# A change to a kernel

A Trainium2 kernel in raw Bass. Each change is traced through the code before it is run; then its result is given, and at the end why.

## The inputs

From the reference program:

~~~python
kernel_name = 'mk_gnn_preln_d2_gnn_r8_14eea4'
~~~

The reference program's inputs, by name, type and shape:

~~~text
x: float32 [12500, 32]
src: int32 [400000]
dst: int32 [400000]
edge_attr_32: float32 [400000, 32]
edge_attr_4: float32 [400000, 4]
edge_weight: float32 [400000]
L1_gnn_W1: float32 [32, 64]
L1_gnn_b1: float32 [64]
L1_gnn_W2: float32 [64, 256]
L1_gnn_b2: float32 [256]
L1_gnn_si_w0: float32 [8, 8]
L1_gnn_si_w1: float32 [8, 8]
~~~

## The kernel

This version passes the check below. Parts that the changes do not touch are left out, as marked.

~~~python
from contextlib import ExitStack
import concourse.bass as bass
from concourse import mybir
P = 128
G = 5
SUP = G * P
HALF = SUP // 2
WIN = 32
R0 = 6
R1 = 6
MUL = 8
D = 4 * MUL
HID = 64
BLK = MUL * MUL
WN = 4 * BLK
PC = 5 * MUL
C110 = 3 ** -0.5
PEG = 3
GB = 8
GT = G - 1
JG = 4
EPS = 1e-5
# ... lines 23 to 25 left out
ALU = mybir.AluOpType
ACT = mybir.ActivationFunctionType
AX = mybir.AxisListType.X
def largest_divisor(n, most):
    return max(k for k in range(1, most + 1) if n % k == 0)
def gnn_two_layers(nc, x, src_t, src_pe, dst_flat, dst_t, ew_t, sh_t, ft, w1_2, b1_2, w2_aug, si_mat, iota,
                   rows, ident, stacked, out):
    N = x.shape[0]
    S = src_t.shape[0]
    T = S * G
    NP = largest_divisor(N, 125)
    J = N // NP
    GR = J // JG
    GU = largest_divisor(GR, 5)
    CH = GR // GU
    SPP = largest_divisor(S, 125)
    SK = S // SPP
    NWIN = -(-N // WIN)
    AW = NWIN * WIN + WIN
    NC = -(-N // (GB * P))
    KD = NC * GB * D
    assert NC * D <= 512
    assert J % JG == 0 and S // R0 >= 2 and GU >= 2
    def uses(r):
        return S // R0 + (1 if r < S % R0 else 0)
    def before(b, r, k):
        return b + (r - k) // R0, (r - k) % R0
    with ExitStack() as ctx:
        def sb(name, shape, dt=F32):
            return ctx.enter_context(nc.sbuf_tensor(name, shape, dt))
        def psum(name, shape):
            return ctx.enter_context(nc.psum_tensor(name, shape, F32))
        def sem(name):
            return ctx.enter_context(nc.semaphore(name))
        def sems(name, ring):
            return [sem(f"{name}{r}") for r in range(ring)]
        h0_dram = nc.dram_tensor("h0_table", [N, D], F32).ap()
        h1_dram = nc.dram_tensor("h1_table", [N, D], F32).ap()
        base_dram = nc.dram_tensor("base_table", [S], I32).ap()
        key_dram = nc.dram_tensor("key_table", [S, 1, P], F32).ap()
        span_dram = nc.dram_tensor("span_table", [S], I32).ap()
        w_ps = psum("w_ps", [P, 2, 3, 512])
        hp_ps = psum("hp_ps", [P, 512])
        sc_ps = psum("sc_ps", [P, 512])
        wts_ps = [w_ps[:, q].rearrange("p k n -> p (k n)")[:, 0:G * WN].rearrange("p (g n) -> p g n", g=G)
                  for q in range(2)]
        sums_ps = sc_ps[:, 0:MUL * PC]
        sums_i = sums_ps.rearrange("p (i c) -> p i c", i=MUL)
        total1_ps = [w_ps[0:D, q, 2, 256:256 + WIN] for q in range(2)]
        fold_ps = w_ps[:].rearrange("p q k n -> p (q k) n")
        total0_ps = [fold_ps[0:D, PEG + q, 0:WIN] for q in range(2)]
        iota_ps, rows_ps = hp_ps[:, 0:WIN], hp_ps[:, WIN:WIN + GB]
        acc = sb("acc", [D, AW])
        x_sb = sb("x_sb", [NP, J * D])
        big = sb("big", [P, max(J * D, KD)])
# ... lines 81 to 87 left out
        rel_sb = sb("rel_sb", [P, T])
# ... lines 89 to 97 left out
        stacked_sb = sb("stacked_sb", [P, WIN])
        reduced_sb = sb("reduced_sb", [P, 2, MUL, 4])
        one_sb = sb("one_sb", [P, 1])
        w1_sb = sb("w1_sb", [P, P])
        b1_sb = sb("b1_sb", [P, 1])
        w2_sb = sb("w2_sb", [P, WN])
        si_raw, si_sb = sb("si_raw", [JG * D, JG * D]), sb("si_sb", [JG * D, JG * D])
        idx = sb("idx", [P, R0, G], I32)
        ew_sb = sb("ew_sb", [P, R0, G])
        z = sb("z", [P, R0, G, D])
        onehot = sb("onehot", [P, R0, G, WIN])
        ft_sb = sb("ft_sb", [P, R1, HALF])
        sh_sb = sb("sh_sb", [P, R1, G, 4])
        hid = sb("hid", [P, 2, SUP])
        coef = sb("coef", [P, 2, G, MUL, 5])
        near = sb("near", [P, G, WIN])
        vsh = sb("vsh", [P, G, MUL, 3])
# ... lines 115 to 129 left out
        x_in, dst_in, dstt_in, const_in, part_in = (
            sem(n) for n in ("x_in", "dst_in", "dstt_in", "const_in", "part_in"))
        key_cut, key_out, consts_ready = sem("key_cut"), sem("key_out"), sem("consts_ready")
        reduced, table_ready, tab_out, tab_in, rel_ready = (
            sem(n) for n in ("reduced", "table_ready", "tab_out", "tab_in", "rel_ready"))
        cleared, ones_set = sem("cleared"), sem("ones_set")
        norm_step, var_step, var_ready, std_ready, h_ready, h_out = (
            sem(n) for n in ("norm_step", "var_step", "var_ready", "std_ready", "h_ready", "h_out"))
        act_staged, pool_staged, folded, added = ([sem(f"{n}{layer}") for layer in (0, 1)] for n in (
            "act_staged", "pool_staged", "folded", "added"))
        res_out = sem("res_out")
        si_scaled, feat_staged, turned, turned_copied, si_done, si_added = (
            sem(n) for n in ("si_scaled", "feat_staged", "turned", "turned_copied", "si_done", "si_added"))
# ... lines 143 to 149 left out
        idx1_in, z1_in, sh_in, ft_in = (sems(n, R1) for n in ("idx1_in", "z1_in", "sh_in", "ft_in"))
        hidpre_ready, hid_ready, wts_ready, wts_used = (
            sem(n) for n in ("hidpre_ready", "hid_ready", "wts_ready", "wts_used"))
        coef_ready, hot1_ready, near_ready = (sem(n) for n in ("coef_ready", "hot1_ready", "near_ready"))
        prod_step, msg1_ready, sum1_ready, sum1_reduced, acc1_done = (
            sem(n) for n in ("prod_step", "msg1_ready", "sum1_ready", "sum1_reduced", "acc1_done"))
        def supertiles(eng, ring, body, lag=0):
            full = S // ring
            for s in range(ring):
                body(0, s, s)
            with eng.Fori(1, full) as b:
                for r in range(ring):
                    body(b, r, None)
            for s in range(full * ring, S + lag):
                body(s // ring, s % ring, s)
        def groups(eng, body):
            for k in range(GU):
                body(k, k, True, 0)
            if GR > GU:
                with eng.Fori(1, GR // GU) as g:
                    for k in range(GU):
                        body(g * GU + k, k, False, g)
# ... lines 172 to 187 left out
        def _(sp):
            sp.dma_start(x_sb[:], x.rearrange("(p j) d -> p (j d)", p=NP)).then_inc(x_in, 16)
            sp.dma_start(key_part[:], src_pe.rearrange("(p k) e -> p (k e)", p=SPP)).then_inc(part_in, 16)
            sp.dma_start(dst_sb[:],
                         dst_flat.rearrange("(p e) -> p e", p=SPP)).then_inc(dst_in, 16)
            sp.dma_start(rel_sb[:].bitcast(I32), dst_t).then_inc(dstt_in, 16)
            for to, of in ((iota_sb, iota), (rows_sb, rows), (id_sb, ident), (stacked_sb, stacked), (w1_sb, w1_2), (b1_sb, b1_2),
                           (w2_sb, w2_aug), (si_raw, si_mat)):
                sp.dma_start(to[:], of).then_inc(const_in, 16)
            def store_features(turn, dram):
                for c in range(CH):
                    sp.wait_ge(h_ready, turn * CH + c + 1)
                    cols = slice(c * J // CH * D, (c + 1) * J // CH * D)
                    sp.dma_start(dram.rearrange("(p j) d -> p (j d)", p=NP)[:, cols], big[0:NP, cols]).then_inc(h_out, 16)
            sp.wait_ge(key_cut, 2)
            sp.dma_start(key_dram.rearrange("(p k) a e -> p (k a e)", p=SPP), key_low[:]).then_inc(key_out, 16)
# ... lines 204 to 251 left out
            def wide_loads(layer, loads):
                with if_wide(sp):
                    with sp.Fori(0, S) as n:
                        sp.wait_ge(wide_free[layer], n + 1)
                        for to, of in loads:
                            sp.dma_start(to, of[n]).then_inc(wide_in[layer], 16)
                    sp.wait_ge(wide_free[layer], S + 1)
            wide_loads(0, [(idx[:, 0, :], src_t), (ew_sb[:, 0, :], ew_t)])
            store_features(1, h1_dram)
            def load1(b, r, s):
# ... lines 262 to 264 left out
                else:
                    sp.wait_ge(z1_in[r], b * 16 * G)
                sp.dma_start(idx[:, r, :], src_t[n]).then_inc(idx1_in[r], 16)
                if s is None or s >= R1:
                    sp.wait_ge(hidpre_ready, n - R1 + 1)
                sp.dma_start(ft_sb[0:2 * D, r, :], ft[n]).then_inc(ft_in[r], 16)
                if s is None or s >= R1:
                    sp.wait_ge(msg1_ready, n - R1 + 1)
                sp.dma_start(sh_sb[:, r].rearrange("p g c -> p (g c)"), sh_t[n]).then_inc(sh_in[r], 16)
            supertiles(sp, R1, load1)
            wide_loads(1, [(idx[:, 0, :], src_t), (ft_sb[0:2 * D, 0, :], ft), (sh_sb[:, 0].rearrange("p g c -> p (g c)"), sh_t)])
            sp.wait_ge(added[1], GR)
            sp.dma_start(out.rearrange("(p j) d -> p (j d)", p=NP), x_sb[:]).then_inc(res_out, 16)
            sp.wait_ge(res_out, 16)
        @block.gpsimd
        def _(pool):
            pool.memset(acc[:], 0.0).then_inc(cleared, 1)
            pool.wait_ge(cleared, 1)
            pool.memset(ft_sb[2 * D:], 0.0).then_inc(cleared, 1)
            pool.wait_ge(cleared, 2)
            pool.memset(hid[HID:], 0.0).then_inc(cleared, 1)
            pool.wait_ge(cleared, 3)
            pool.memset(hid[HID:HID + 1], 1.0).then_inc(ones_set, 1)
            pool.wait_ge(ones_set, 1)
            pool.memset(one_sb[:], 1.0).then_inc(ones_set, 1)
            def gathers(ring, rows, idx_in, z_in, used, tiles):
                def gather(b, r, s):
                    n = b * ring + r
                    pool.wait_ge(idx_in[r], (b + 1) * 16)
                    if s is None or s >= ring:
                        pool.nop(nofuse=True)
                        pool.wait_ge(used, n - ring + 1)
                    pool.nop(nofuse=True)
                    for u in range(tiles):
                        pool.indirect_dma_start(
                            z[:, r, u, :], None, rows,
                            bass.IndirectOffsetOnAxis(ap=idx[:, r, u:u + 1], axis=0)).then_inc(z_in[r], 16)
                return gather
            pool.wait_ge(ones_set, 2)
            pool.nop(nofuse=True)
            pool.wait_ge(h_out, 16 * CH)
            pool.memset(table[:, N // P * D:KD], 0.0).then_inc(table_padded, 1)
            supertiles(pool, R0, gathers(R0, h0_dram, idx0_in, z0_in, sum0_ready, GT))
            def wide_gathers(layer, rows, loads):
                with if_wide(pool):
                    with pool.Fori(0, S) as n:
                        pool.wait_ge(wide_in[layer], (n + 1) * 16 * loads)
                        pool.nop(nofuse=True)
                        for u in range(G):
                            pool.indirect_dma_start(
                                z[:, 0, u, :], None, rows,
                                bass.IndirectOffsetOnAxis(ap=idx[:, 0, u:u + 1], axis=0)).then_inc(wide_z[layer], 16)
            wide_gathers(0, h0_dram, 2)
            def pool_stages(layer):
                pool.wait_ge((acc0_done, acc1_done)[layer], S)
                with if_wide(pool):
                    pool.wait_ge(wide_free[layer], S + 1)
                def stage_share(n, k, first, g):
                    if not first:
                        pool.wait_ge(folded[layer], n - GU + 1)
                        pool.nop(nofuse=True)
                    stage_columns(pool.tensor_copy, n, k, (3,), pool_staged[layer])
                groups(pool, stage_share)
            pool_stages(0)
            pool.wait_ge(folded[0], GR)
            pool.memset(acc[:], 0.0).then_inc(cleared, 1)
            pool.wait_ge(h_out, 32 * CH)
            pool.nop(nofuse=True)
            supertiles(pool, R1, gathers(R1, h1_dram, idx1_in, z1_in, msg1_ready, G))
            wide_gathers(1, h1_dram, 3)
            pool_stages(1)
        @block.scalar
        def _(act):
            act.wait_ge(var_ready, 1)
            nc.scalar.activation(st_std[:], st_eps[:], ACT.Sqrt).then_inc(std_ready, 1)
            act.wait_ge(const_in, 16 * 8)
            nc.scalar.activation(si_sb[:], si_raw[:], ACT.Copy, scale=MUL ** -0.5).then_inc(si_scaled, 1)
            w2_110 = w2_sb[:].rearrange("p (i c) -> p i c", i=MUL)[:, :, 0:MUL]
            nc.scalar.activation(w2_110, w2_110, ACT.Copy, scale=C110)
            nc.scalar.activation(iota_ps, iota_sb[:], ACT.Copy).then_inc(consts_ready, 1)
            nc.scalar.activation(rows_ps, rows_sb[:], ACT.Copy).then_inc(consts_ready, 1)
            act.wait_ge(table_in, 16 * (4 + (N % P > 0)))
            for t in range(2):
                for h, half in enumerate(table_halves):
                    if t > 0:
                        act.wait_ge(split_dve, h + 1)
                    nc.scalar.activation(flat_parts[:, t, half], table[:, half], ACT.Copy).then_inc(split_act, 1)
            def weigh(b, r, s):
                n = b * R0 + r
# ... lines 354 to 384 left out
            def copy_turned(n, k):
                act.wait_ge(turned, n + 1)
                nc.scalar.activation(stage[:, k], fold_ps[:, k, 0:NP], ACT.Copy
                                     ).then_inc(turned_copied, 1)
            def si_copies(n, k, first, g):
                stage_feat(n, k, first, g)
                if not first or k >= 1:
                    copy_turned(n - 1, (k - 1) % GU)
            groups(act, si_copies)
            copy_turned(GR - 1, GU - 1)
            def relu_halves(q):
                nc.scalar.activation(hid[0:HID, q, 0:HALF], hp_ps[0:HID, 0:HALF], ACT.Relu, bias=b1_sb[0:HID])
                nc.scalar.activation(hid[0:HID, q, HALF:SUP], hp_ps[HID:P, 0:HALF], ACT.Relu,
                                     bias=b1_sb[HID:P]).then_inc(hid_ready, 1)
            def scale_rows(n, r, q):
                for u in range(G):
                    last = nc.scalar.activation(coef[:, q, u, :, 1:5], z[:, r, u, :].rearrange("p (i c) -> p i c", c=4),
                                                ACT.Copy, scale=sh_sb[:, r, u, 0:1])
                last.then_inc(coef_ready, 1)
            def relu(b, r, s):
                n = b * R1 + r
                q = r % 2
                if s == 0:
                    act.wait_ge(ones_set, 2)
                act.wait_ge(hidpre_ready, n + 1)
                if s is None or s >= 2:
                    act.wait_ge(wts_ready, n - 1)
                relu_halves(q)
                if s is None or s >= 1:
                    act.wait_ge(hot1_ready, n)
                for u in range(G):
                    last = nc.scalar.activation(near[:, u, :], iota_sb[:], ACT.Abs, scale=-1.0,
                                                bias=rel_sb[:, bass.ds(n * G + u, 1)])
                last.then_inc(near_ready, 1)
                act.wait_ge(z1_in[r], (b + 1) * 16 * G)
                act.wait_ge(sh_in[r], (b + 1) * 16)
                if s is None or s >= 2:
                    act.wait_ge(wts_used, n - 1)
                scale_rows(n, r, q)
                act.wait_ge(near_ready, n + 1)
                nc.scalar.activation(onehot[:, r], near[:], ACT.Relu, scale=-1.0, bias=one_sb[:]).then_inc(hot1_ready, 1)
            supertiles(act, R1, relu)
            act.wait_ge(acc1_done, S)
            with if_wide(act):
                with act.Fori(0, S) as n:
                    act.wait_ge(hidpre_ready, n + S + 1)
                    act.nop(nofuse=True)
                    relu_halves(0)
                    act.wait_ge(wide_z[1], (n + 1) * 16 * G)
                    act.nop(nofuse=True)
                    act.wait_ge(wide_in[1], (n + 1) * 48)
# ... lines 436 to 440 left out
        def _(pe):
# ... lines 442 to 464 left out
            supertiles(pe, R0, sum0, lag=4)
            def wide_sums(layer, before, sums):
                with if_wide(pe):
                    with pe.Fori(0, S) as n:
# ... lines 469 to 476 left out
                                   start=(u == 0), stop=(u == G - 1))
                return mm
            wide_sums(0, lambda n: None, wide_sums0)
            pe.wait_ge(const_in, 16 * 8)
            def folds(layer):
                def fold(n, k, first, g):
                    pe.wait_ge(act_staged[layer], n + 1)
                    pe.wait_ge(pool_staged[layer], n + 1)
# ... lines 485 to 490 left out
            pe.wait_ge(si_scaled, 1)
            pe.wait_ge(ones_set, 2)
            def self_interaction(n, k):
                pe.wait_ge(turned_copied, n + 1)
                pe.matmul(fold_ps[0:NP, k, P:2 * P], stage[:, k], si_sb[:],
                          start=True, stop=True).then_inc(si_done, 1)
            def turn(n, k, first, g):
                pe.wait_ge(feat_staged, n + 1)
                if first:
                    pe.wait_ge(added[0], GR)
                else:
                    pe.wait_ge(si_added, n - GU + 1)
                pe.transpose(fold_ps[:, k, 0:NP], feat[0:NP, k], id_sb[0:NP, 0:NP]).then_inc(turned, 1)
                if not first or k >= 1:
                    self_interaction(n - 1, (k - 1) % GU)
            groups(pe, turn)
            self_interaction(GR - 1, GU - 1)
            def hidden(r):
                return pe.matmul(hp_ps[:, 0:HALF], w1_sb[:], ft_sb[:, r, :], start=True, stop=True)
            def weights(q, meanwhile=lambda: None):
                for u in (4, 0, 1, 2, 3):
                    if u == 3:
                        meanwhile()
                    mm = pe.matmul(wts_ps[q][:, u, :], hid[:, q, u * P:(u + 1) * P], w2_sb[:],
                                   start=True, stop=True)
                return mm
            def window_sums(r, v):
                quarter = MUL * PC // 4
                def columns(u):
                    return prod[:, v, u].rearrange("p i c -> p (i c)")
                def part(k):
                    return slice(k * WIN, (k + 1) * WIN)
                for u in range(G - 1):
                    pe.matmul(sums_ps[part(u), :], onehot[:, r, u, :], columns(u), start=True, stop=False)
                for u in range(G):
                    pe.matmul(sums_i[part(u % 4), 0, 2 * MUL:PC], onehot[:, r, u, :], tail[:, v, u, :],
                              start=False, stop=False)
                for k in range(4):
                    cols = slice(k * quarter, (k + 1) * quarter)
                    mm = pe.matmul(sums_ps[part(k), cols], onehot[:, r, G - 1, :], columns(G - 1)[:, cols],
                                   start=False, stop=True)
                return mm
            def fold_sums(k, q):
                return pe.matmul(total1_ps[q], reduced_sb[:, k].rearrange("p o c -> p (o c)"), stacked_sb[:],
                                 start=True, stop=True)
            def edge_layer(b, r, s):
                n = b * R1 + r
                q = (r - 1) % 2
                if s is None or s < S:
                    pe.wait_ge(ft_in[r], (b + 1) * 16)
                    if s is None or s >= 1:
                        pe.wait_ge(hid_ready, n)
                    hidden(r).then_inc(hidpre_ready, 1)
                if s == 1:
                    pe.wait_ge(si_added, GR)
                if s is None or 1 <= s <= S:
                    pe.wait_ge(hid_ready, n)
                if s is None or 3 <= s <= S + 2:
                    pe.wait_ge(wts_used, n - 2)
                if s is not None and s >= S + 3:
                    pe.wait_ge(acc1_done, n - 7)
                def total():
                    if s is None or s >= 6:
                        pe.wait_ge(sum1_reduced, n - 5)
                        return fold_sums(r % 2, q)
                if s is None or 1 <= s <= S:
                    weights(q, total).then_inc(wts_ready, 1)
                elif s > S:
                    total().then_inc(wts_ready, 1)
                if s is None or 3 <= s <= S + 2:
                    v = (r - 3) % R1
                    pe.wait_ge(msg1_ready, n - 2)
                    pe.wait_ge(hot1_ready, n - 2)
                    if s is None or s >= 4:
                        pe.wait_ge(sum1_reduced, n - 3)
                    window_sums(v, v % 3).then_inc(sum1_ready, 1)
            supertiles(pe, R1, edge_layer, lag=6)
            def wide_weights(n):
                pe.wait_ge(wide_in[1], (n + 1) * 48)
                pe.nop(nofuse=True)
                hidden(0).then_inc(hidpre_ready, 1)
                pe.wait_ge(hid_ready, n + S + 1)
                pe.nop(nofuse=True)
                weights(0).then_inc(wts_ready, 1)
            def wide_sums1(turn):
                window_sums(0, 0).then_inc(wide_partial, 1)
# ... lines 577 to 582 left out
        def _(dve):
            def view(t):
                return t[0:NP, 0:J * D].rearrange("p (j d) -> p j d", d=D)
            def centre(first, count, step, ready, at):
                def columns(t):
                    return view(t)[:, bass.ds(first, count), :]
# ... lines 589 to 626 left out
            nc.vector.tensor_copy(least_i[:], least[:]).then_inc(table_ready, 1)
            nc.vector.tensor_tensor(span_i[:], most[:], least[:], ALU.subtract).then_inc(table_ready, 1)
            dve.wait_ge(dstt_in, 16)
            dve.wait_ge(tab_in, 48)
            nc.vector.tensor_tensor(rel_sb[:].rearrange("p (s g) -> p s g", g=G),
                                    rel_sb[:].bitcast(I32).rearrange("p (s g) -> p s g", g=G),
                                    base_bc[:].unsqueeze(2).to_broadcast([P, S, G]),
                                    ALU.subtract).then_inc(rel_ready, 1)
            nc.vector.tensor_reduce(span_max[:], span_row[:], AX, ALU.max).then_inc(span_ready, 1)
            dve.wait_ge(rel_ready, 1)
            dve.wait_ge(const_in, 16 * 8)
            for t in range(2):
                for h, half in enumerate(table_halves):
                    dve.wait_ge(split_act, t * 2 + h + 1)
                    rest = flat_parts[:, 2, half] if t else table[:, half]
                    nc.vector.tensor_tensor(rest, table[:, half], flat_parts[:, t, half], ALU.subtract
                                            ).then_inc(split_dve, 1)
            def tile_columns(t, n):
                return t[:, bass.ds(n * G, G)]
            def one_hots(n, r, slots):
                return nc.vector.tensor_tensor(
                    onehot[:, r], slots.unsqueeze(1).to_broadcast([P, G, WIN]),
                    tile_columns(rel_sb, n).unsqueeze(2).to_broadcast([P, G, WIN]), ALU.is_equal)
            def first_column(n):
                return dve.value_load(base_row[0:1, bass.ds(n, 1)], min_val=0, max_val=N - 1)
            def take_sums(n, s, base, done, total_ps):
                if s is None or s >= 1:
                    dve.wait_ge(done, n)
                at = acc[:, bass.ds(base, WIN)]
                nc.vector.tensor_tensor(at, at, total_ps, ALU.add).then_inc(done, 1)
            def make_pick(n, b, r, s):
                k = r % PEG
                dve.wait_ge(keys_in[k], (b * (R0 // PEG) + r // PEG + 1) * 16)
                if s is None or s >= PEG:
                    dve.wait_ge(picked, n - PEG + 1)
# ... lines 662 to 681 left out
            def layer0(b, r, s):
# ... lines 683 to 685 left out
                if s is None or s < S:
                    make_pick(n, b, r, s)
                if s is None or 3 <= s <= S + 2:
                    bv, v = before(b, r, 3)
                    one_hots(n - 3, v, iota_ps)
                    select_group(n - 3, bv, v)
                if s is None or s >= 5:
                    if s == 5:
                        dve.wait_ge(cleared, 1)
                    base = first_column(n - 5)
                    dve.wait_ge(sum0_ready, n - 4)
                    take_sums(n - 5, None if s is None else s - 5, base, acc0_done, total0_ps[(r - 5) % 2])
            supertiles(dve, R0, layer0, lag=5)
            def wide_supertiles(layer, before, last_add, total_ps, between=lambda turn: None):
                free, stepped, hot, summed = wide_free[layer], wide_step[layer], wide_hot[layer], wide_sum[layer]
                added = wide_added[layer]
# ... lines 702 to 755 left out
            STEPS = 4
            def reduce_sums(k):
                nc.vector.tensor_reduce(reduced_sb[:, k, :, 0],
                                        sums_i[:, :, 0:2 * MUL].rearrange("p i (b o) -> p o i b", b=2),
                                        mybir.AxisListType.XY, ALU.add)
                return nc.vector.tensor_reduce(reduced_sb[:, k, :, 1:4].rearrange("p o m -> p m o"),
                                               sums_i[:, :, 2 * MUL:PC].rearrange("p i (m o) -> p m o i", m=3),
                                               AX, ALU.add)
            def products(n, r, q, v, ready, take, reduce):
                def step(i):
                    dve.wait_ge(prod_step, n * STEPS + i)
                wts = w_ps[:, q].rearrange("p k n -> p (k n)")[:, 0:G * WN].rearrange("p (e c) -> p e c", c=4 * MUL)
                cf = coef[:, q].rearrange("p g i c -> p (g i) c")
                pr = prod[:, v].rearrange("p g i c -> p (g i) c")
                z_g = z[:, r].rearrange("p g (i c) -> p g i c", c=4)
                z_s = z[:, r].rearrange("p g (i c) -> p (g i) c", c=4)[:, :, 0:1]
                sh1 = sh_sb[:, r, :, 1:4]
                nc.vector.tensor_tensor(vsh[:], z_g[:, :, :, 1:4], sh1.unsqueeze(2).to_broadcast([P, G, MUL, 3]),
                                        ALU.mult).then_inc(prod_step, 1)
                step(1)
                nc.vector.tensor_reduce(cf[:, :, 0], vsh[:].rearrange("p g i m -> p (g i) m"), AX, ALU.add
                                        ).then_inc(prod_step, 1)
                dve.wait_ge(wts_ready, ready)
                nc.vector.tensor_tensor(p011[:].rearrange("p g i o -> p (g i) o"), wts[:, :, 2 * MUL:3 * MUL],
                                        z_s.to_broadcast([P, G * MUL, MUL]), ALU.mult).then_inc(prod_step, 1)
                take()
                dve.wait_ge(coef_ready, n + 1)
                nc.vector.tensor_tensor(pr[:, :, 2 * MUL:PC].rearrange("p e (m o) -> p e m o", m=3),
                                        wts[:, :, 3 * MUL:4 * MUL].unsqueeze(2).to_broadcast([P, G * MUL, 3, MUL]),
                                        cf[:, :, 2:5].unsqueeze(3).to_broadcast([P, G * MUL, 3, MUL]), ALU.mult)
                step(2)
                nc.vector.tensor_tensor(pr[:, :, 0:2 * MUL].rearrange("p e (b o) -> p e b o", b=2),
                                        wts[:, :, 0:2 * MUL].rearrange("p e (b o) -> p e b o", b=2),
                                        cf[:, :, 0:2].unsqueeze(3).to_broadcast([P, G * MUL, 2, MUL]), ALU.mult
                                        ).then_inc(wts_used, 1)
                step(3)
                nc.vector.tensor_reduce(t011[:], p011[:].rearrange("p g i o -> p g o i"), AX, ALU.add
                                        ).then_inc(prod_step, 1)
                reduce()
                step(4)
                nc.vector.tensor_tensor(tail[:, v].rearrange("p g (m o) -> p g m o", m=3),
                                        t011[:].unsqueeze(2).to_broadcast([P, G, 3, MUL]),
                                        sh1.unsqueeze(3).to_broadcast([P, G, 3, MUL]), ALU.mult).then_inc(msg1_ready, 1)
            def layer1(b, r, s):
                n = b * R1 + r
                q = r % 2
                if s == 5:
                    dve.wait_ge(cleared, 4)
                base = first_column(n - 5) if s is None or s >= 5 else None
                def take():
                    if base is not None:
                        take_sums(n - 5, None if s is None else s - 5, base, acc1_done, total1_ps[q])
                def reduce():
                    if s is None or 3 <= s <= S + 2:
                        dve.wait_ge(sum1_ready, n - 2)
                        reduce_sums((r - 3) % 2).then_inc(sum1_reduced, 1)
                if s is None or s < S:
                    dve.wait_ge(z1_in[r], (b + 1) * 16 * G)
                    dve.wait_ge(sh_in[r], (b + 1) * 16)
                    products(n, r, q, r % 3, n + 1, take, reduce)
                else:
                    dve.wait_ge(wts_ready, n + 1)
                    take()
                    reduce()
            supertiles(dve, R1, layer1, lag=5)
            def wide_messages1(n):
                dve.wait_ge(wide_in[1], (n + 1) * 48)
                products(n + S, 0, 0, 0, n + S + 6, lambda: None, lambda: None)
            def wide_reduce(turn):
                dve.wait_ge(wide_partial, turn + 1)
                dve.nop(nofuse=True)
                reduce_sums(0).then_inc(wide_reduced, 1)
            wide_supertiles(1, wide_messages1, acc1_done, total1_ps[0], wide_reduce)
            groups(dve, lambda n, k, first, g: add_folded(1, n, k))
def kernel(**inputs):
# ... lines 831 to 834 left out
    N, E = a["x"].shape[0], a["src"].shape[0]
    S = E // SUP
    assert S * SUP == E
    w1 = a["L1_gnn_W1"]
    w1_2 = np.zeros((P, P), w1.dtype)
    w1_2[:D, :HID], w1_2[D:2 * D, HID:] = w1, w1
    b1_2 = np.concatenate([a["L1_gnn_b1"], a["L1_gnn_b1"]])[:, None]
    w2 = np.concatenate([a["L1_gnn_W2"], a["L1_gnn_b2"][None]]).reshape(HID + 1, 4, BLK)
    w2_aug = np.zeros((P, WN), w2.dtype)
    w2_aug[:HID + 1] = w2[:, [3, 0, 1, 2]].reshape(HID + 1, 4, MUL, MUL).transpose(0, 2, 1, 3).reshape(HID + 1, WN)
    si_mat = np.zeros((JG, D, JG, D), w1.dtype)
    for j in range(JG):
        si_mat[j, 0::4, j, 0::4] = a["L1_gnn_si_w0"]
# ... lines 848 to 850 left out
    stacked = np.tile(alpha * np.eye(WIN, dtype=np.float32), (P // WIN, 1))
    order = np.concatenate([np.arange(MUL)[:, None], MUL + np.arange(3 * MUL).reshape(MUL, 3)], axis=1).reshape(D)
    arrays = {
# ... lines 854 to 857 left out
        "dst_t": a["dst"].reshape(S * G, P).T,
        "ew_t": a["edge_weight"].reshape(S, G, P).transpose(0, 2, 1),
        "sh_t": a["edge_attr_4"].reshape(S, G, P, 4).transpose(0, 2, 1, 3).reshape(S, P, G * 4),
        "ft": a["edge_attr_32"].reshape(S, 2, HALF, D).transpose(0, 1, 3, 2).reshape(S, 2 * D, HALF),
        "w1_2": w1_2, "b1_2": b1_2, "w2_aug": w2_aug, "si_mat": si_mat.reshape(JG * D, JG * D),
        "iota": np.tile(np.arange(WIN, dtype=np.float32), (P, 1)),
        "rows": np.arange(GB * P, dtype=np.float32).reshape(GB, P).T,
        "ident": np.eye(P, dtype=np.float32),
        "stacked": stacked,
    }
    nc = bacc.Bacc("TRN2", target_bir_lowering=False, num_devices=1)
    sent, args = {}, []
    for name, v in arrays.items():
        v = np.ascontiguousarray(v)
        sent[f"in_{name}"] = v
        args.append(nc.dram_tensor(f"in_{name}", v.shape, mybir.dt.from_np(v.dtype), kind="ExternalInput").ap())
    args.append(nc.dram_tensor("out_0", (N, D), F32, kind="ExternalOutput").ap())
# ... lines 875 to 878 left out
~~~

## The check

Each version is built for the chip and then run in the instruction-level simulator with its race detector on. The run must end, and the outputs must be finite and agree with the reference within bounds. A version can fail by a data race, a semaphore race, a deadlock, NaN or inf, wrong values, a read of memory that it has not written, or a refusal by the build. The simulator fills memory that was never written with NaN and refuses most reads of bytes that still belong to an earlier tile. The race detector takes semaphore waits and drains, with what follows from them, as order. Queue order serves between TensorE's matmuls and transposes, except in the row-tile case below; on another engine it does not order a compute instruction's write after an earlier compute instruction's read, whatever the distance. It also counts as data races, when nothing orders them, two engines on one PSUM bank and 32-partition quadrant, reads included; two matmuls from different row tiles of one tiling mode into one bank and quadrant; and two Pool instructions in which different Q7 cores both read or both write the same 16 partitions, the cores being counted from each operand's start partition. A wait on an engine's compute instruction covers its earlier compute instructions. Most reads of SBUF or PSUM bytes last written under another tensor's name are refused, padding included.

## Change 1, to the kernel above

~~~diff
--- before.py
+++ after.py
@@ -28,8 +28,8 @@
 AX = mybir.AxisListType.X
 def largest_divisor(n, most):
     return max(k for k in range(1, most + 1) if n % k == 0)
-def gnn_two_layers(nc, x, src_t, src_pe, dst_flat, dst_t, ew_t, sh_t, ft, w1_2, b1_2, w2_aug, si_mat, iota,
-                   rows, ident, stacked, out):
+def gnn_two_layers(nc, x, src_t, src_pe, dst_flat, dst_t, ew_t, sh_t, ft, w1_2, b1_2, w2_2, si_mat, iota,
+                   rows, ident, stacked, b2_2, marks, out):
     N = x.shape[0]
     S = src_t.shape[0]
     T = S * G
@@ -48,8 +48,8 @@
     assert J % JG == 0 and S // R0 >= 2 and GU >= 2
     def uses(r):
         return S // R0 + (1 if r < S % R0 else 0)
-    def before(b, r, k):
-        return b + (r - k) // R0, (r - k) % R0
+    def before(b, r, ring, k):
+        return b + (r - k) // ring, (r - k) % ring
     with ExitStack() as ctx:
         def sb(name, shape, dt=F32):
             return ctx.enter_context(nc.sbuf_tensor(name, shape, dt))
@@ -71,9 +71,10 @@
                   for q in range(2)]
         sums_ps = sc_ps[:, 0:MUL * PC]
         sums_i = sums_ps.rearrange("p (i c) -> p i c", i=MUL)
-        total1_ps = [w_ps[0:D, q, 2, 256:256 + WIN] for q in range(2)]
+        total1_ps = [w_ps[0:D, q, 2, 384:384 + WIN] for q in range(2)]
         fold_ps = w_ps[:].rearrange("p q k n -> p (q k) n")
         total0_ps = [fold_ps[0:D, PEG + q, 0:WIN] for q in range(2)]
+        hidden_ps = [w_ps[:, q, 2, 0:HALF] for q in range(2)]
         iota_ps, rows_ps = hp_ps[:, 0:WIN], hp_ps[:, WIN:WIN + GB]
         acc = sb("acc", [D, AW])
         x_sb = sb("x_sb", [NP, J * D])
@@ -98,17 +99,20 @@
         stacked_sb = sb("stacked_sb", [P, WIN])
         reduced_sb = sb("reduced_sb", [P, 2, MUL, 4])
         one_sb = sb("one_sb", [P, 1])
-        w1_sb = sb("w1_sb", [P, P])
+        w1_sb = sb("w1_sb", [2 * D, P])
         b1_sb = sb("b1_sb", [P, 1])
         w2_sb = sb("w2_sb", [P, WN])
+        b2_sb, b2_rest = sb("b2_sb", [P, 2 * WN]), sb("b2_rest", [P, 2, 2 * WN])
+        marks_sb = sb("marks_sb", [P, 3])
+        b2_rows, ones_sb = sb("b2_rows", [P, 2 * WN], BF16), sb("ones_sb", [P, P], BF16)
         si_raw, si_sb = sb("si_raw", [JG * D, JG * D]), sb("si_sb", [JG * D, JG * D])
         idx = sb("idx", [P, R0, G], I32)
         ew_sb = sb("ew_sb", [P, R0, G])
         z = sb("z", [P, R0, G, D])
         onehot = sb("onehot", [P, R0, G, WIN])
-        ft_sb = sb("ft_sb", [P, R1, HALF])
+        ft_sb = sb("ft_sb", [2 * D, R1, HALF])
         sh_sb = sb("sh_sb", [P, R1, G, 4])
-        hid = sb("hid", [P, 2, SUP])
+        hid = sb("hid", [P, 2, HALF])
         coef = sb("coef", [P, 2, G, MUL, 5])
         near = sb("near", [P, G, WIN])
         vsh = sb("vsh", [P, G, MUL, 3])
@@ -133,6 +137,7 @@
         reduced, table_ready, tab_out, tab_in, rel_ready = (
             sem(n) for n in ("reduced", "table_ready", "tab_out", "tab_in", "rel_ready"))
         cleared, ones_set = sem("cleared"), sem("ones_set")
+        w2_scaled, bias_step, bias_ready = sem("w2_scaled"), sem("bias_step"), sem("bias_ready")
         norm_step, var_step, var_ready, std_ready, h_ready, h_out = (
             sem(n) for n in ("norm_step", "var_step", "var_ready", "std_ready", "h_ready", "h_out"))
         act_staged, pool_staged, folded, added = ([sem(f"{n}{layer}") for layer in (0, 1)] for n in (
@@ -192,7 +197,7 @@
                          dst_flat.rearrange("(p e) -> p e", p=SPP)).then_inc(dst_in, 16)
             sp.dma_start(rel_sb[:].bitcast(I32), dst_t).then_inc(dstt_in, 16)
             for to, of in ((iota_sb, iota), (rows_sb, rows), (id_sb, ident), (stacked_sb, stacked), (w1_sb, w1_2), (b1_sb, b1_2),
-                           (w2_sb, w2_aug), (si_raw, si_mat)):
+                           (w2_sb, w2_2), (si_raw, si_mat), (b2_sb, b2_2), (marks_sb, marks)):
                 sp.dma_start(to[:], of).then_inc(const_in, 16)
             def store_features(turn, dram):
                 for c in range(CH):
@@ -267,26 +272,20 @@
                 sp.dma_start(idx[:, r, :], src_t[n]).then_inc(idx1_in[r], 16)
                 if s is None or s >= R1:
                     sp.wait_ge(hidpre_ready, n - R1 + 1)
-                sp.dma_start(ft_sb[0:2 * D, r, :], ft[n]).then_inc(ft_in[r], 16)
+                sp.dma_start(ft_sb[:, r, :], ft[n]).then_inc(ft_in[r], 16)
                 if s is None or s >= R1:
                     sp.wait_ge(msg1_ready, n - R1 + 1)
                 sp.dma_start(sh_sb[:, r].rearrange("p g c -> p (g c)"), sh_t[n]).then_inc(sh_in[r], 16)
             supertiles(sp, R1, load1)
-            wide_loads(1, [(idx[:, 0, :], src_t), (ft_sb[0:2 * D, 0, :], ft), (sh_sb[:, 0].rearrange("p g c -> p (g c)"), sh_t)])
+            wide_loads(1, [(idx[:, 0, :], src_t), (ft_sb[:, 0, :], ft), (sh_sb[:, 0].rearrange("p g c -> p (g c)"), sh_t)])
             sp.wait_ge(added[1], GR)
             sp.dma_start(out.rearrange("(p j) d -> p (j d)", p=NP), x_sb[:]).then_inc(res_out, 16)
             sp.wait_ge(res_out, 16)
         @block.gpsimd
         def _(pool):
             pool.memset(acc[:], 0.0).then_inc(cleared, 1)
-            pool.wait_ge(cleared, 1)
-            pool.memset(ft_sb[2 * D:], 0.0).then_inc(cleared, 1)
-            pool.wait_ge(cleared, 2)
-            pool.memset(hid[HID:], 0.0).then_inc(cleared, 1)
-            pool.wait_ge(cleared, 3)
-            pool.memset(hid[HID:HID + 1], 1.0).then_inc(ones_set, 1)
-            pool.wait_ge(ones_set, 1)
             pool.memset(one_sb[:], 1.0).then_inc(ones_set, 1)
+            pool.memset(ones_sb[:], 1.0).then_inc(ones_set, 1)
             def gathers(ring, rows, idx_in, z_in, used, tiles):
                 def gather(b, r, s):
                     n = b * ring + r
@@ -337,10 +336,11 @@
         def _(act):
             act.wait_ge(var_ready, 1)
             nc.scalar.activation(st_std[:], st_eps[:], ACT.Sqrt).then_inc(std_ready, 1)
-            act.wait_ge(const_in, 16 * 8)
+            act.wait_ge(const_in, 16 * 10)
             nc.scalar.activation(si_sb[:], si_raw[:], ACT.Copy, scale=MUL ** -0.5).then_inc(si_scaled, 1)
-            w2_110 = w2_sb[:].rearrange("p (i c) -> p i c", i=MUL)[:, :, 0:MUL]
-            nc.scalar.activation(w2_110, w2_110, ACT.Copy, scale=C110)
+            for t, n in ((w2_sb, MUL), (b2_sb, 2 * MUL)):
+                cols = t[:].rearrange("p (i c) -> p i c", i=n)[:, :, 0:MUL]
+                nc.scalar.activation(cols, cols, ACT.Copy, scale=C110).then_inc(w2_scaled, 1)
             nc.scalar.activation(iota_ps, iota_sb[:], ACT.Copy).then_inc(consts_ready, 1)
             nc.scalar.activation(rows_ps, rows_sb[:], ACT.Copy).then_inc(consts_ready, 1)
             act.wait_ge(table_in, 16 * (4 + (N % P > 0)))
@@ -392,10 +392,8 @@
                     copy_turned(n - 1, (k - 1) % GU)
             groups(act, si_copies)
             copy_turned(GR - 1, GU - 1)
-            def relu_halves(q):
-                nc.scalar.activation(hid[0:HID, q, 0:HALF], hp_ps[0:HID, 0:HALF], ACT.Relu, bias=b1_sb[0:HID])
-                nc.scalar.activation(hid[0:HID, q, HALF:SUP], hp_ps[HID:P, 0:HALF], ACT.Relu,
-                                     bias=b1_sb[HID:P]).then_inc(hid_ready, 1)
+            def relu_hidden(q):
+                return nc.scalar.activation(hid[:, q], hidden_ps[q], ACT.Relu, bias=b1_sb[:])
             def scale_rows(n, r, q):
                 for u in range(G):
                     last = nc.scalar.activation(coef[:, q, u, :, 1:5], z[:, r, u, :].rearrange("p (i c) -> p i c", c=4),
@@ -403,33 +401,36 @@
                 last.then_inc(coef_ready, 1)
             def relu(b, r, s):
                 n = b * R1 + r
-                q = r % 2
+                if s is None or s < S:
+                    if s == 0:
+                        act.wait_ge(ones_set, 2)
+                    act.wait_ge(hidpre_ready, n + 1)
+                    if s is None or s >= 2:
+                        act.wait_ge(wts_ready, n - 1)
+                    relu_hidden(r % 2).then_inc(hid_ready, 1)
                 if s == 0:
-                    act.wait_ge(ones_set, 2)
-                act.wait_ge(hidpre_ready, n + 1)
+                    return
+                bv, v = before(b, r, R1, 1)
                 if s is None or s >= 2:
-                    act.wait_ge(wts_ready, n - 1)
-                relu_halves(q)
-                if s is None or s >= 1:
-                    act.wait_ge(hot1_ready, n)
+                    act.wait_ge(hot1_ready, n - 1)
                 for u in range(G):
                     last = nc.scalar.activation(near[:, u, :], iota_sb[:], ACT.Abs, scale=-1.0,
-                                                bias=rel_sb[:, bass.ds(n * G + u, 1)])
+                                                bias=rel_sb[:, bass.ds((n - 1) * G + u, 1)])
                 last.then_inc(near_ready, 1)
-                act.wait_ge(z1_in[r], (b + 1) * 16 * G)
-                act.wait_ge(sh_in[r], (b + 1) * 16)
-                if s is None or s >= 2:
-                    act.wait_ge(wts_used, n - 1)
-                scale_rows(n, r, q)
-                act.wait_ge(near_ready, n + 1)
-                nc.scalar.activation(onehot[:, r], near[:], ACT.Relu, scale=-1.0, bias=one_sb[:]).then_inc(hot1_ready, 1)
-            supertiles(act, R1, relu)
+                act.wait_ge(z1_in[v], (bv + 1) * 16 * G)
+                act.wait_ge(sh_in[v], (bv + 1) * 16)
+                if s is None or s >= 3:
+                    act.wait_ge(wts_used, n - 2)
+                scale_rows(n - 1, v, v % 2)
+                act.wait_ge(near_ready, n)
+                nc.scalar.activation(onehot[:, v], near[:], ACT.Relu, scale=-1.0, bias=one_sb[:]).then_inc(hot1_ready, 1)
+            supertiles(act, R1, relu, lag=1)
             act.wait_ge(acc1_done, S)
             with if_wide(act):
                 with act.Fori(0, S) as n:
                     act.wait_ge(hidpre_ready, n + S + 1)
                     act.nop(nofuse=True)
-                    relu_halves(0)
+                    relu_hidden(0).then_inc(hid_ready, 1)
                     act.wait_ge(wide_z[1], (n + 1) * 16 * G)
                     act.nop(nofuse=True)
                     act.wait_ge(wide_in[1], (n + 1) * 48)
@@ -477,7 +478,7 @@
                                    start=(u == 0), stop=(u == G - 1))
                 return mm
             wide_sums(0, lambda n: None, wide_sums0)
-            pe.wait_ge(const_in, 16 * 8)
+            pe.wait_ge(const_in, 16 * 10)
             def folds(layer):
                 def fold(n, k, first, g):
                     pe.wait_ge(act_staged[layer], n + 1)
@@ -505,14 +506,20 @@
                     self_interaction(n - 1, (k - 1) % GU)
             groups(pe, turn)
             self_interaction(GR - 1, GU - 1)
-            def hidden(r):
-                return pe.matmul(hp_ps[:, 0:HALF], w1_sb[:], ft_sb[:, r, :], start=True, stop=True)
-            def weights(q, meanwhile=lambda: None):
-                for u in (4, 0, 1, 2, 3):
-                    if u == 3:
-                        meanwhile()
-                    mm = pe.matmul(wts_ps[q][:, u, :], hid[:, q, u * P:(u + 1) * P], w2_sb[:],
-                                   start=True, stop=True)
+            def hidden(r, q):
+                return pe.matmul(hidden_ps[q], w1_sb[:], ft_sb[:, r, :], start=True, stop=True)
+            def weights(q):
+                for k, cols in enumerate((2 * WN, 2 * WN, WN)):
+                    rows = slice(32 * k, 32 * k + 3)
+                    pe.matmul(w_ps[:, q, k, 0:cols], ones_sb[rows, :], b2_rows[rows, 0:cols], start=True, stop=False)
+                for j in range(2):
+                    for k in range(2):
+                        half = slice(k * HID, (k + 1) * HID)
+                        pe.matmul(w_ps[:, q, k, j * WN:(j + 1) * WN], hid[half, q, j * P:(j + 1) * P], w2_sb[half, :],
+                                  start=False, stop=(j == 1))
+                for k in range(2):
+                    half = slice(k * HID, (k + 1) * HID)
+                    mm = pe.matmul(w_ps[half, q, 2, 0:WN], hid[half, q, 2 * P:HALF], w2_sb[half, :], start=False, stop=True)
                 return mm
             def window_sums(r, v):
                 quarter = MUL * PC // 4
@@ -535,28 +542,17 @@
                                  start=True, stop=True)
             def edge_layer(b, r, s):
                 n = b * R1 + r
-                q = (r - 1) % 2
+                q = r % 2
+                if s == 0:
+                    pe.wait_ge(si_added, GR)
+                    pe.wait_ge(bias_ready, 1)
+                if s is None or 2 <= s <= S + 1:
+                    pe.wait_ge(wts_used, n - 1)
+                elif s >= S + 2:
+                    pe.wait_ge(acc1_done, n - 5)
                 if s is None or s < S:
                     pe.wait_ge(ft_in[r], (b + 1) * 16)
-                    if s is None or s >= 1:
-                        pe.wait_ge(hid_ready, n)
-                    hidden(r).then_inc(hidpre_ready, 1)
-                if s == 1:
-                    pe.wait_ge(si_added, GR)
-                if s is None or 1 <= s <= S:
-                    pe.wait_ge(hid_ready, n)
-                if s is None or 3 <= s <= S + 2:
-                    pe.wait_ge(wts_used, n - 2)
-                if s is not None and s >= S + 3:
-                    pe.wait_ge(acc1_done, n - 7)
-                def total():
-                    if s is None or s >= 6:
-                        pe.wait_ge(sum1_reduced, n - 5)
-                        return fold_sums(r % 2, q)
-                if s is None or 1 <= s <= S:
-                    weights(q, total).then_inc(wts_ready, 1)
-                elif s > S:
-                    total().then_inc(wts_ready, 1)
+                    hidden(r, q).then_inc(hidpre_ready, 1)
                 if s is None or 3 <= s <= S + 2:
                     v = (r - 3) % R1
                     pe.wait_ge(msg1_ready, n - 2)
@@ -564,11 +560,19 @@
                     if s is None or s >= 4:
                         pe.wait_ge(sum1_reduced, n - 3)
                     window_sums(v, v % 3).then_inc(sum1_ready, 1)
-            supertiles(pe, R1, edge_layer, lag=6)
+                if s is None or s >= 4:
+                    pe.wait_ge(sum1_reduced, n - 3)
+                    total = fold_sums(q, q)
+                if s is None or s < S:
+                    pe.wait_ge(hid_ready, n + 1)
+                    weights(q).then_inc(wts_ready, 1)
+                else:
+                    total.then_inc(wts_ready, 1)
+            supertiles(pe, R1, edge_layer, lag=4)
             def wide_weights(n):
                 pe.wait_ge(wide_in[1], (n + 1) * 48)
                 pe.nop(nofuse=True)
-                hidden(0).then_inc(hidpre_ready, 1)
+                hidden(0, 0).then_inc(hidpre_ready, 1)
                 pe.wait_ge(hid_ready, n + S + 1)
                 pe.nop(nofuse=True)
                 weights(0).then_inc(wts_ready, 1)
@@ -634,13 +638,28 @@
                                     ALU.subtract).then_inc(rel_ready, 1)
             nc.vector.tensor_reduce(span_max[:], span_row[:], AX, ALU.max).then_inc(span_ready, 1)
             dve.wait_ge(rel_ready, 1)
-            dve.wait_ge(const_in, 16 * 8)
+            dve.wait_ge(const_in, 16 * 10)
             for t in range(2):
                 for h, half in enumerate(table_halves):
                     dve.wait_ge(split_act, t * 2 + h + 1)
                     rest = flat_parts[:, 2, half] if t else table[:, half]
                     nc.vector.tensor_tensor(rest, table[:, half], flat_parts[:, t, half], ALU.subtract
                                             ).then_inc(split_dve, 1)
+            dve.wait_ge(w2_scaled, 2)
+            first, second = b2_rest[:, 0], b2_rest[:, 1]
+            nc.vector.tensor_copy(b2_rows[:], b2_sb[:]).then_inc(bias_step, 1)
+            dve.wait_ge(bias_step, 1)
+            nc.vector.tensor_tensor(first, b2_sb[:], b2_rows[:], ALU.subtract).then_inc(bias_step, 1)
+            dve.wait_ge(bias_step, 2)
+            nc.vector.tensor_copy(b2_rows[:], first).then_inc(bias_step, 1)
+            dve.wait_ge(bias_step, 3)
+            nc.vector.tensor_tensor(second, first, b2_rows[:], ALU.subtract).then_inc(bias_step, 1)
+            nc.vector.tensor_scalar(b2_sb[:], b2_sb[:], marks_sb[:, 0:1], None, ALU.mult).then_inc(bias_step, 1)
+            dve.wait_ge(bias_step, 5)
+            nc.vector.scalar_tensor_tensor(first, first, marks_sb[:, 1:2], b2_sb[:], ALU.mult, ALU.add).then_inc(bias_step, 1)
+            dve.wait_ge(bias_step, 6)
+            nc.vector.scalar_tensor_tensor(b2_rows[:], second, marks_sb[:, 2:3], first, ALU.mult, ALU.add
+                                           ).then_inc(bias_ready, 1)
             def tile_columns(t, n):
                 return t[:, bass.ds(n * G, G)]
             def one_hots(n, r, slots):
@@ -686,7 +705,7 @@
                 if s is None or s < S:
                     make_pick(n, b, r, s)
                 if s is None or 3 <= s <= S + 2:
-                    bv, v = before(b, r, 3)
+                    bv, v = before(b, r, R0, 3)
                     one_hots(n - 3, v, iota_ps)
                     select_group(n - 3, bv, v)
                 if s is None or s >= 5:
@@ -799,16 +818,16 @@
             def layer1(b, r, s):
                 n = b * R1 + r
                 q = r % 2
-                if s == 5:
-                    dve.wait_ge(cleared, 4)
-                base = first_column(n - 5) if s is None or s >= 5 else None
+                if s == 4:
+                    dve.wait_ge(cleared, 2)
+                base = first_column(n - 4) if s is None or s >= 4 else None
                 def take():
                     if base is not None:
-                        take_sums(n - 5, None if s is None else s - 5, base, acc1_done, total1_ps[q])
+                        take_sums(n - 4, None if s is None else s - 4, base, acc1_done, total1_ps[q])
                 def reduce():
-                    if s is None or 3 <= s <= S + 2:
-                        dve.wait_ge(sum1_ready, n - 2)
-                        reduce_sums((r - 3) % 2).then_inc(sum1_reduced, 1)
+                    if s is None or 2 <= s <= S + 1:
+                        dve.wait_ge(sum1_ready, n - 1)
+                        reduce_sums(q).then_inc(sum1_reduced, 1)
                 if s is None or s < S:
                     dve.wait_ge(z1_in[r], (b + 1) * 16 * G)
                     dve.wait_ge(sh_in[r], (b + 1) * 16)
@@ -817,10 +836,10 @@
                     dve.wait_ge(wts_ready, n + 1)
                     take()
                     reduce()
-            supertiles(dve, R1, layer1, lag=5)
+            supertiles(dve, R1, layer1, lag=4)
             def wide_messages1(n):
                 dve.wait_ge(wide_in[1], (n + 1) * 48)
-                products(n + S, 0, 0, 0, n + S + 6, lambda: None, lambda: None)
+                products(n + S, 0, 0, 0, n + S + 5, lambda: None, lambda: None)
             def wide_reduce(turn):
                 dve.wait_ge(wide_partial, turn + 1)
                 dve.nop(nofuse=True)
@@ -836,12 +855,14 @@
     S = E // SUP
     assert S * SUP == E
     w1 = a["L1_gnn_W1"]
-    w1_2 = np.zeros((P, P), w1.dtype)
+    w1_2 = np.zeros((2 * D, P), w1.dtype)
     w1_2[:D, :HID], w1_2[D:2 * D, HID:] = w1, w1
     b1_2 = np.concatenate([a["L1_gnn_b1"], a["L1_gnn_b1"]])[:, None]
-    w2 = np.concatenate([a["L1_gnn_W2"], a["L1_gnn_b2"][None]]).reshape(HID + 1, 4, BLK)
-    w2_aug = np.zeros((P, WN), w2.dtype)
-    w2_aug[:HID + 1] = w2[:, [3, 0, 1, 2]].reshape(HID + 1, 4, MUL, MUL).transpose(0, 2, 1, 3).reshape(HID + 1, WN)
+    def by_input(t):
+        return t.reshape(-1, 4, MUL, MUL)[:, [3, 0, 1, 2]].transpose(0, 2, 1, 3).reshape(-1, WN)
+    w2_2 = np.tile(by_input(a["L1_gnn_W2"]), (2, 1))
+    b2_2 = np.tile(by_input(a["L1_gnn_b2"]), (P, 2))
+    marks = (np.arange(P)[:, None] % 32 == np.arange(3)).astype(np.float32)
     si_mat = np.zeros((JG, D, JG, D), w1.dtype)
     for j in range(JG):
         si_mat[j, 0::4, j, 0::4] = a["L1_gnn_si_w0"]
@@ -858,12 +879,13 @@
         "dst_t": a["dst"].reshape(S * G, P).T,
         "ew_t": a["edge_weight"].reshape(S, G, P).transpose(0, 2, 1),
         "sh_t": a["edge_attr_4"].reshape(S, G, P, 4).transpose(0, 2, 1, 3).reshape(S, P, G * 4),
-        "ft": a["edge_attr_32"].reshape(S, 2, HALF, D).transpose(0, 1, 3, 2).reshape(S, 2 * D, HALF),
-        "w1_2": w1_2, "b1_2": b1_2, "w2_aug": w2_aug, "si_mat": si_mat.reshape(JG * D, JG * D),
+        "ft": a["edge_attr_32"].reshape(S, 2 * G, P // 2, D)[:, [0, 1, 2, 3, 8, 4, 5, 6, 7, 9]].reshape(
+            S, 2, HALF, D).transpose(0, 1, 3, 2).reshape(S, 2 * D, HALF),
+        "w1_2": w1_2, "b1_2": b1_2, "w2_2": w2_2, "si_mat": si_mat.reshape(JG * D, JG * D),
         "iota": np.tile(np.arange(WIN, dtype=np.float32), (P, 1)),
         "rows": np.arange(GB * P, dtype=np.float32).reshape(GB, P).T,
         "ident": np.eye(P, dtype=np.float32),
-        "stacked": stacked,
+        "stacked": stacked, "b2_2": b2_2, "marks": marks,
     }
     nc = bacc.Bacc("TRN2", target_bir_lowering=False, num_devices=1)
     sent, args = {}, []
~~~

### Trace

**Step 1. The diff in its order.**
- Signature: `w2_aug` becomes `w2_2`; `b2_2` and `marks` are added.
- `before` takes a ring length.
- PSUM: `total1_ps[q]` moves to columns 384:416 of bank (q,2); the new `hidden_ps[q]` is columns 0:320 of bank (q,2).
- SBUF: `w1_sb` and `ft_sb` go to 64 partitions, `hid` to `[P,2,HALF]`; `b2_sb`, `b2_rest`, `marks_sb`, `b2_rows`, `ones_sb` are new.
- Semaphores: `w2_scaled`, `bias_step`, `bias_ready`.
- SP: ten constant loads; full-height `ft_sb` loads.
- Pool: the `ft_sb` and `hid` memsets go with their waits; `ones_sb` is set.
- ACT: two scalings; `relu_hidden`; near/one-hot/scale lag by one turn.
- PE: `hidden(r, q)`, a new `weights`, a reordered `edge_layer`, lag 4.
- DVE: the bias split; `layer1` lags shift; the wide count becomes S+5.
- Host: permuted `ft`, new `w2_2`, `b2_2`, `marks`.

**Step 2. Does the edge permutation match the tiles?** `ft` is cut into ten blocks of 64 in order 0,1,2,3,8 / 4,5,6,7,9. Half 0 columns 0:256 are tiles 0 and 1, and columns 256:320 are block 8, the first 64 edges of tile 4. Half 1 gives tiles 2 and 3 and block 9. `weights` writes bank k, columns j*256, from half k, so the tile is 2k+j. Tile 4 goes to `w_ps[half, q, 2, 0:WN]`, with the output half equal to the hid half. The mapping is right.

**Step 3. Is the bias split right?** `b2_rows` first holds the bf16 part of b2, `first` is the remainder, `b2_rows` then holds the bf16 part of `first`, and `second` is what is left. The marks pick b2 on rows 32k, `first` on 32k+1, `second` on 32k+2, and the last write rounds each to bf16. A K=3 matmul against ones sums the three parts. The wait `bias_step` ≥ 5 covers the `second` subtraction and the in-place multiply; ≥ 6 covers the rewrite of `first`. `w2_scaled` ≥ 2 covers both ACT scalings, and PE waits `bias_ready` at s == 0. Each `b2_2` row has 512 columns, viewed as 16 groups of 32 by ACT, with 8 scaled. This closes.

**Step 4. Pool and initialised memory.** `cleared` now reaches 1, then 2 at the layer-1 memset; `layer1` waits 2. `ones_set` reaches 2 from two memsets of different buffers, both starting at partition 0, so the Q7 cores do not cross. `ft_sb`, `w1_sb` and `hid` are written whole by DMA or by ACT before use, so the removed memsets leave no unwritten row.

**Step 5. Row tiles in `weights`.** Bank 0 takes the bias from rows 0–2 and weights from rows 0–63. Bank 1 takes bias rows 32–34 and weights rows 64–127. The bias is K=3 in 32-row mode and the weights are in 64-row mode, so these are not two row tiles of one mode. In bank 2 the two 64-row matmuls go to partitions 0–63 and 64–127, separate quadrants. `hidden` (rows 0–63) also writes bank 2 over all quadrants, but the `hid_ready` wait stands between it and `weights`. Each bias matmul has `start=True` and clears its whole bank on four quadrants; the following groups accumulate on bits it set. The total at 384:416 keeps its data, since only bits are cleared (the Trainium skill, PSUM page).

**Step 6. Semaphore counts.** `wts_ready` gains S+4 in the main loop (lag 4), and the wide turn n needs S+4+n+1 = n+S+5, matching the diff. DVE at trip m waits `wts_ready` ≥ m+1. `wts_used` ≥ n−1 before `hidden(n)` means tile n−2 has been read; `take` in that trip comes earlier on DVE, so its read of the total in the same bank is covered too.

**Step 7. Deadlock by hand.** PE turn 4: `wts_used` ≥ 3 (tile 2), then `msg1_ready` ≥ 2 and `hot1_ready` ≥ 2 (tile 1), `sum1_reduced` ≥ 1 (tile 0). DVE `layer1(2)` reduces tile 0 after `sum1_ready` ≥ 1, given in PE turn 3 by `window_sums(0, ...)`, which needs only `msg1_ready` ≥ 1. ACT turn 4 needs `wts_ready` ≥ 3. No cycle appears. In the tail, s = S+3 waits `acc1_done` ≥ S−2, from DVE trip S+1, which needs only `wts_ready` S+2. This closes as well.

**Step 8. Who touches bank (q,2) between `hidden` and `weights`?** In turn n the PE issues `hidden(r, q).then_inc(hidpre_ready, 1)`, then `window_sums` into sc_ps, then `pe.wait_ge(sum1_reduced, n - 3)` and `total = fold_sums(q, q)`, and only then `pe.wait_ge(hid_ready, n + 1)`. `fold_sums` writes `w_ps[0:D, q, 2, 384:416]`: bank (q,2), quadrant 0. Meanwhile `relu_hidden(q)` on ACT reads `w_ps[:, q, 2, 0:HALF]`, the same bank in all four quadrants, once `hidpre_ready` ≥ n+1. Does anything order them?

Turn 4, q = 0: `hidden(4, 0)` raises `hidpre_ready` to 5, and ACT reads bank (0,2). PE before the fold waits for:
- `hot1_ready` ≥ 2, given in ACT body 2.
- `msg1_ready` ≥ 2, from DVE trip 1.
- `sum1_reduced` ≥ 1, from DVE trip 2, which had waited `coef_ready` ≥ 3, given in ACT body 3.

A wait covers earlier ACT instructions, and the relu of turn 4 is in body 4, later than all of these. In the other direction the relu waits `hidpre_ready` ≥ 5 and `wts_ready` ≥ 3, both raised before the fold. So no wait orders the ACT read and the PE write either way.

**Step 9. Middle and end.** In general the fold of turn n knows ACT only through `coef_ready` n−1, given in body n−1; relu n follows it. The pair repeats every turn from 4 to S−1, and ends at s ≥ S because no `hidden` is issued. S is at least 12 by `S // R0 >= 2`, so these turns exist.

**Step 10. Do disjoint columns excuse it?** Columns 0:320 and 384:416 differ, but the Trainium skill's PSUM page says two engines in one bank and quadrant collide even at disjoint columns. The check counts that pair as a data race. The window sums placed between make a timed overlap less likely, yet they are no order against ACT.

**Step 11. Rest.** `wide_sums1`, `wide_supertiles` and the middle of `if_wide` are partly left out and are not guessed at. SBUF grows by under 5 KiB per partition with `hid` halved; the total cannot be formed from the printed lines.

**Step 12. Forecast.** Values, counts and initialisation trace clean. The one fault is the fold's write into bank (q,2), quadrant 0, unordered with the relu's read of that bank, first met in layer-1 turn 4. The race detector works from waits, so it should report this on every schedule: a PSUM bank conflict between PE and ACT.

Verdict before the run: it fails with a data race (chance of passing: 8 in 100).

### Result

The version failed with a data race.

~~~text
PsumBankConflict: PSUM bank conflict (core 0): PE WRITE(w_ps) and the earlier Activation READ(w_ps) both use PSUM bank 2, partitions 0-31, and nothing orders them: the earlier instruction is Activation instruction #3299 and engine PE is only synchronized with Activation instructions through #3297.
Prior Instruction I-1785 : ACT Activation wait:S[wts_ready]>=3 out=[dt.float32@hid_set:[[640, 128], [1, 320]]] in=[dt.float32@w_ps_set+1024:[[3072, 128], [1, 320]], dt.float32@b1_sb_set:[[1, 128], [1, 1]], 1, 0] func=ActivationFunctionType.Relu  update:S[hid_ready]++1
Current Instruction I-3113 :  PE Matmult wait:S[sum1_reduced]>=1 out=[dt.float32@w_ps_set+1408:[[3072, 32], [1, 32]]] in=[dt.float32@stacked_sb_set:[[32, 128], [1, 32]], dt.float32@reduced_sb_set:[[64, 128], [1, 32]]] start_tensor_calc=True stop_tensor_calc=True tile_size=(128, 32) tile_position=(0, 0) 
~~~

## Trying a fix

Step 8 found it: I-3113 is turn 4's `fold_sums`, waiting `sum1_reduced` ≥ 1. I-1785, Activation #3299, is that turn's relu; PE knows Activation only through #3297. The fold needs `hid_ready` ≥ n+1 first. Moving that wait keeps the early hidden matmul and window sums.

~~~diff
--- before.py
+++ after.py
@@ -561,9 +561,10 @@
                         pe.wait_ge(sum1_reduced, n - 3)
                     window_sums(v, v % 3).then_inc(sum1_ready, 1)
+                if s is None or s < S:
+                    pe.wait_ge(hid_ready, n + 1)
                 if s is None or s >= 4:
                     pe.wait_ge(sum1_reduced, n - 3)
                     total = fold_sums(q, q)
                 if s is None or s < S:
-                    pe.wait_ge(hid_ready, n + 1)
                     weights(q).then_inc(wts_ready, 1)
                 else:
~~~

The fold now follows relu n through `hid_ready`, and tail folds follow the last relu by turn S−1's wait. The relu does not need this fold, so no cycle appears, and no count changes. DVE still takes the total after `wts_ready`; the bias matmul clears bits there, not data. The remaining risk is a hidden second fault, in the mixed tile sizes of `weights` or in left-out lines. Chance of passing: 83 in 100.

The patched version passed the check.

The run confirms that moving `pe.wait_ge(hid_ready, n + 1)` ahead of the fold orders the pair, and it showed no second fault; the patched version was not run on a chip. This cures the fault. It gives up the overlap of the fold with the same turn's Relu. Another place would be the fold before `hidden(r, q)`, with its `sum1_reduced` wait moved along; that version was not run.

## Why change 1 failed

The deciding rule comes from the check and the Trainium skill's PSUM page: two engines on one bank and 32-partition quadrant collide, whatever the columns. By that page a chip would be harmed whenever the two overlap (PSUM_COLLISION, wrong reads); how often they would overlap was not measured. In the kernel before the change the hidden values sat in `hp_ps`, a different PSUM tensor from the total.

The trace in hindsight. The forecast was right. Steps 8 and 10 decided it and hold. One step is false. Step 7 says `window_sums(0, ...)` in PE turn 3 "needs only `msg1_ready` ≥ 1": the PE also waits `hot1_ready` >= 1 there and `wts_used` >= 2 earlier in that turn, raised in ACT body 1 and DVE trip 1, so no cycle follows. Its tail clause leaves out that `take()` in DVE trip S+1 also waits `acc1_done` >= S−3, raised by the DVE one trip before. Again no cycle follows, and `take()` raises `acc1_done` before `reduce()` waits `sum1_ready` >= S. The list of PE waits in step 8 leaves out `wts_used` >= 3, raised in DVE trip 2 after the same `coef_ready` wait, and the `hid_ready` >= 4 of turn 3; both reach ACT only up to body 3, so its conclusion stands. The patched version's pass settles, on the paths that the run took, the doubts over the bias split, the permutation, the counts and deadlock in the simulator. Step 11 rightly left the partly omitted `wide_sums1` and `wide_supertiles` open.

To carry over. When two PSUM results come to share a bank, list every engine's access to that bank per quadrant, whatever the columns, and find the waits that order each pair of accesses from two different engines; here the wait for the reader stood one statement after the second writer.
